# A change to a kernel

A Trainium2 kernel in raw Bass. Each change is traced through the code before it is run; then its result is given, and at the end why.

## The inputs

From the reference program:

~~~python
kernel_name = 'mk_seq_postln_d1_jaxref_r8_d602ba'
_drawn_inputs = setup_inputs
def setup_inputs(seed: int=0):
    np.random.seed(seed)
    _w = jnp.asarray
    def _L0_attn_setup():
        import jax, jax.numpy as jnp
        import numpy as np
        DIM = 128
        N_HEADS = 16
        B, T = (2, 256)
        key = jax.random.key(seed)
        ks = jax.random.split(key, 9)
        s = 1.0 / np.sqrt(DIM)
        return {'x': jax.random.normal(ks[0], (B, T, DIM), dtype=jnp.float32), 'Wq': jax.random.normal(ks[1], (DIM, DIM), dtype=jnp.float32) * s, 'bq': jnp.zeros((DIM,), dtype=jnp.float32), 'Wk': jax.random.normal(ks[2], (DIM, DIM), dtype=jnp.float32) * s, 'bk': jnp.zeros((DIM,), dtype=jnp.float32), 'Wv': jax.random.normal(ks[3], (DIM, DIM), dtype=jnp.float32) * s, 'bv': jnp.zeros((DIM,), dtype=jnp.float32), 'Wo': jax.random.normal(ks[4], (DIM, DIM), dtype=jnp.float32) * s, 'bo': jnp.zeros((DIM,), dtype=jnp.float32)}
    _L0_attn_in = _L0_attn_setup()
    def _L0_ffn_setup():
        import jax, jax.numpy as jnp
        import numpy as np
        B, S, D, E, F = (2, 128, 128, 14, 256)
        key = jax.random.key(seed)
        k0, k1, k2, k3 = jax.random.split(key, 4)
        h = jax.random.normal(k0, (B, S, D), jnp.float32)
        gate_w = jax.random.normal(k1, (E, D), jnp.float32) * 0.02
        w1 = jax.random.normal(k2, (E, D, F), jnp.float32) * (1.0 / np.sqrt(D).astype(np.float32))
        b1 = jnp.zeros((E, F), jnp.float32)
        w2 = jax.random.normal(k3, (E, F, D), jnp.float32) * (1.0 / np.sqrt(F).astype(np.float32))
        b2 = jnp.zeros((E, D), jnp.float32)
        return {'h': h, 'gate_w': gate_w, 'w1': w1, 'b1': b1, 'w2': w2, 'b2': b2}
    _L0_ffn_in = _L0_ffn_setup()
    _d = {'L0_attn_x': _L0_attn_in['x'], 'L0_attn_Wq': _L0_attn_in['Wq'], 'L0_attn_bq': _L0_attn_in['bq'], 'L0_attn_Wk': _L0_attn_in['Wk'], 'L0_attn_bk': _L0_attn_in['bk'], 'L0_attn_Wv': _L0_attn_in['Wv'], 'L0_attn_bv': _L0_attn_in['bv'], 'L0_attn_Wo': _L0_attn_in['Wo'], 'L0_attn_bo': _L0_attn_in['bo'], 'L0_ffn_gate_w': _L0_ffn_in['gate_w'], 'L0_ffn_w1': _L0_ffn_in['w1'], 'L0_ffn_b1': _L0_ffn_in['b1'], 'L0_ffn_w2': _L0_ffn_in['w2'], 'L0_ffn_b2': _L0_ffn_in['b2']}
    _x0 = _d['L0_attn_x']
    _d['L0_attn_x'] = jax.random.normal(jax.random.fold_in(jax.random.key(seed), 1), (8, 512, 128), dtype=_x0.dtype)
    del _x0
    return _d
def setup_inputs(seed=0):
    import zlib
    import numpy as np
    out = dict(_drawn_inputs(seed))
    spreads = {'L0_attn_bq': (0.0, 0.63),
     'L0_attn_bk': (0.0, 0.8),
     'L0_attn_bv': (0.0, 0.1),
     'L0_attn_bo': (0.0, 0.1),
     'L0_ffn_b1': (0.0, 0.348),
     'L0_ffn_b2': (0.0, 0.1)}
    factors = {}
    for name, (base, spread) in spreads.items():
        noise = np.random.default_rng([zlib.crc32(name.encode()), seed]).standard_normal(out[name].shape)
        drawn = base * np.exp(spread * noise) if base else spread * noise
        out[name] = jnp.asarray(drawn.astype(out[name].dtype))
    for name, factor in factors.items():
        out[name] = (out[name] * factor).astype(out[name].dtype)
    return out
~~~

## The kernel

This version passes the check below. Parts that the changes do not touch are left out, as marked.

~~~python
from contextlib import ExitStack
import concourse.bass as bass
from concourse import mybir
ALU = mybir.AluOpType
ACT = mybir.ActivationFunctionType
AX = mybir.AxisListType
F32 = mybir.dt.float32
F32R = mybir.dt.float32r
BF16 = mybir.dt.bfloat16
I32 = mybir.dt.int32
def post_ln_attention_moe(nc, x, xT, WqT, bq, WkT, bk, WvT, bv, WoT, bo, gateT, w1, b1T, w2, b2, out):
    B, T, D = x.shape
    P = 128
    H = 16
    HD = D // H
    NQ = T // P
    NG = H // 4
    E, _, F = w1.shape
    FC = F // P
    NTOK = B * T
    TILES = NTOK // P
    TOPK = 2
    REG = NTOK + P
    ROW = D + 4
    DUMP = E * REG
    STEP = 16
    LAG = 2
    LOOK = 4
    WR = 4
    B1_AT, W2_AT, B2_AT, WCOLS = F, F + FC, 2 * F + FC, 2 * F + FC + D
    FIN = 4
    NT = NTOK * TOPK // P + E - 1
    KNOWN = B - 2
    FULL = 32
    assert FULL <= (KNOWN * T * TOPK - E * (P - 1)) // P
    SCALE = 1.0 / float(D) ** 0.5
    EPS = 1e-5
    NEG = -1e30
    NBANK = 10
    NUNIT = 5
    EB = NQ * E
    with ExitStack() as ctx:
        def sb(name, shape, dt=F32):
            return ctx.enter_context(nc.sbuf_tensor(name, shape, dt))
        def sem(name):
            return ctx.enter_context(nc.semaphore(name))
        dq = nc.dram_tensor("dq", [H, HD, 8, T], BF16).ap()
        dk = nc.dram_tensor("dk", [2, H, HD, 8, T], BF16).ap()
        xs_dram = nc.dram_tensor("xs_dram", [DUMP + P, ROW], F32).ap()
        o_dram = nc.dram_tensor("o_dram", [TOPK * NTOK, D], F32).ap()
        ident = sb("ident", [P, P])
# ... lines 52 to 57 left out
        DG = D + E
# ... lines 59 to 73 left out
        kst = sb("kst", [P, NG, 2, 2, T], BF16)
# ... lines 75 to 79 left out
        TB = T // 32
# ... lines 81 to 93 left out
        x1s = [[sb(f"x1_{parity}_{choice}", [P, NQ, ROW]) for choice in ("first", "second")]
               for parity in ("even", "odd")]
# ... lines 96 to 118 left out
        rest = sb("rest", [P, 1])
        tabs_i = sb("tabs_i", [P, E], I32)
        first_free = sb("first_free", [1, E], I32)
        tile_no = sb("tile_no", [P, 1])
        tile_tab = sb("tile_tab", [P, 2])
        tile_ei = [sb(n, [2, P], I32) for n in ("tiles_first", "tiles_rest")]
        pad = sb("pad", [P, ROW])
        gw = sb("gw", [P, 6, TILES])
        xs = sb("xs", [P, STEP, ROW])
        xsT = sb("xsT", [P, 2, P])
        w_cur = sb("w_cur", [P, WR, WCOLS])
        hT_sb = sb("hT_sb", [P, 2, F])
        PICK = 8
        PICKS = ((0, 1, 2), (0, 2), (0, 4), (0,))
        PICK_OF = {("q", 1): (0, 0), ("q", 2): (1, 3), ("q", 3): (3, 4), ("k", 1): (0, 2), ("k", 2): (2, 1), ("k", 3): (3, 0)}
        picks = probs[:].rearrange("p u h t -> p (u h t)").bitcast(BF16)[:, 0:len(PICKS) * (PICK + 2 * P)].rearrange(
            "p (n x) -> p n x", n=len(PICKS))
        k_ones = sb("k_ones", [P, 1])
        y_sb = probs[:, 0, 0, 0:STEP * D].rearrange("p (n d) -> p n d", d=D)
        diag = probs[:].rearrange("p u h t -> p (u h t)")[:, STEP * D:(STEP + B * TOPK * NQ) * D].rearrange(
            "p (q k i w) -> p q k i w", q=B, k=TOPK, i=NQ)
# ... lines 140 to 146 left out
        psum = ctx.enter_context(nc.psum_tensor("psum", [P, 8, T], F32))
# ... lines 148 to 151 left out
        S = {n: sem(n) for n in """
# ... lines 153 to 167 left out
        ITEMS = ("m", "ot", "q", "k", "va", "vb", "on", "woa", "wob", "rk")
        filled = {n: sem(n + "_filled") for n in ITEMS if n not in ("ot", "on")}
        drained = {n: sem(n + "_drained") for n in ITEMS if n not in ("q", "k")}
# ... lines 171 to 177 left out
        MISC = {
# ... lines 179 to 181 left out
        PART_STEP = 2
        UNIT_AT = {1: 0, 3: 1, 5: 2, 7: 3, 9: 4}
        UNIT_PARTS = ([(0, 3, 0)], [(1, 3, 0)], [(0, 2, 0), (0, 0, 3 * P)], [(1, 2, 0), (1, 0, 3 * P)],
                      [(0, 1, 0), (1, 1, 2 * P)])
        M_AT = 3
        PV_AT = {6: (0,), 7: (1,), 9: (3, 2)}
        PV_MASKS = {0: 4, 1: 4, 3: 5, 2: 6}
        OT_AT = 0
        FOLD_AT = {0: 0, 3: 1, 6: 2}
        SHARED_AT = {(1, 4): "woa", (1, 6): "wob", (3, 9): "rk"}
        STATS_AT = {(1, 5): (0, 1), (1, 7): (2, 3)}
        AGGR_AT = (1, 8)
        LOGITS_AT = (2, 2)
        LN_AT = {(2, 6): (0, 1), (2, 8): (2, 3)}
        TOP_AT = {(2, 4): (0,), (2, 6): (1,), (2, 8): (2,), (3, 1): (3,), (3, 2): (4,), (3, 4): (5,), (3, 6): (6,)}
        RANK_AT = {(0, 1): (0,), (0, 3): (1,), (0, 5): (2,)}
        NTOP = 13
        LAST = {
# ... lines 200 to 207 left out
        TABLE_AT = ((2, 6), (3, 2), (3, 6), (3, 7))
        BIAS_AT = (0, 3)
        SCATTER_AT = {(0, 1): (0, 1), (1, 0): (2,), (1, 1): (3,), (2, 0): (4, 5), (2, 1): (6, 7)}
        def live(b):
            return 0 <= b < B
        def closing(b):
            return b == B - 1
        def misc_of(b):
            return LAST["misc"] if closing(b) else MISC
        def ahead(b, c, n):
            return b + (c + n) // NG, (c + n) % NG
        def owner(b, c, item):
            if item == "m":
                bb, cc = ahead(b, c, 1)
                return bb, cc, bb * NG + cc
            bb = b + {"q": 1, "k": 2, "va": 0, "vb": 0}.get(item, -1)
            return bb, None, bb
        ORDER = sorted(MISC)
        def before(b, c, k):
            n = ORDER.index((3, 9) if misc_of(b)[c, k] == "rk" else (c, k))
            bb = b
            for _ in range(3 * len(ORDER)):
                n -= 1
                if n < 0:
                    n, bb = len(ORDER) - 1, bb - 1
                item = MISC[ORDER[n]]
                ob, _, count = owner(bb, ORDER[n][0], item)
                if live(ob):
                    return item, count + 1
            return None
        def batches(body):
            for b in range(-1, B + 1):
                body(b, b % 2)
        def lookup(engine, row, top, j):
            at = j if j < FULL else j - FULL
            _, found = nc.values_load_multi_w_load_instructions(
                tile_ei[j >= FULL][row:row + 1, at:at + LOOK], engines=(engine,), min_val=0, max_val=top,
                skip_runtime_bounds_check_because="the table's entries are clamped as they are made")
            return found
        def y_bank(j):
            return psum[:, 4 + (j % 2 if j < FULL else j % 4), 0:D]
        TAIL = {
            "pe": {(0, 5): (0, 1), (0, 7): (2,), (0, 9): (3,), (1, 0): (4, 5), (1, 4): (6,),
                   (1, 6): (7, 8, 9, 10, 11)},
            "act": {(0, 5): (0, 1, 2, 3), (1, 0): (4, 5), (1, 4): (6, 7, 8), (2, 4): (9, 10), (3, 2): (11,)},
            "dve": {(0, 9): (4,), (1, 1): (5, 6), (1, 5): (7,), (1, 9): (8,), (2, 5): (9,), (2, 9): (10,),
                    (3, 3): (11,), (3, 7): (12,)}}
        DVE_AHEAD = 4
        SPREADS = ((0, 1), (2, 3), (4, 5), (6,), (7,))
        POOL_ADDS = {0: 0, 2: 0, 4: 1}
        TAIL_STEPS = {"pe": 12, "act": 12, "dve": 13}
        TABLE_STEP = 13
        TAKE_STEP = 16
        OUT_AHEAD = 4
        OUT_FIRST = 9
        FIRST_STEPS = 16
        TAB_STEPS = 13
        DIAG_FROM = 14
        def tile_live(j, count=NT):
            return 0 <= j < count
        def seg(g, j):
            h = g % 2
            at = {0: h * T, 1: 2 * T + h * T, 3: 2 * T + h * T + 3 * P, 2: 4 * T + h * 2 * P}[j]
            return at, T - P * j
        def pad_rows(eng, engine, first, end):
            eng.wait_ge(S["free_known"], 1)
            _, rows = nc.values_load_multi_w_load_instructions(
                first_free[0:1, first:end], engines=(engine,), min_val=0, max_val=DUMP,
                skip_runtime_bounds_check_because="a region holds every token and a tile more")
            for row in rows:
                eng.dma_start(xs_dram[bass.ds(row, P), :], pad[:]).then_inc(S["padded"], 16)
        block = ctx.enter_context(nc.Block())
        @block.sync
        def _(sp):
# ... lines 282 to 288 left out
            def load_weights():
                sp.dma_start(xTv_sb[:], xT[0]).then_inc(S["xTv_loaded"], 16)
                sp.dma_start(wv_sb[:, 0:D], WvT).then_inc(S["weights_loaded"], 16)
            def load_wo():
                for g in range(4):
                    for dst, src in ((wo_sb[32 * g:32 * g + 32, 0:D], WoT), (bv_sb[32 * g:32 * g + 32, :], bv)):
                        sp.dma_start(dst, src.rearrange("(c g d) n -> g c (d n)", c=NG, g=4)[g]
                                     ).then_inc(S["wo_loaded"], 16)
                sp.dma_start(bo_bc[:], bo.to_broadcast([P, D])).then_inc(S["wo_loaded"], 16)
            def load_biases():
                sp.dma_start(b1_sb[:], b1T).then_inc(S["experts_loaded"], 16)
                sp.dma_start(experts[:, :, B2_AT:WCOLS],
                             b2.to_broadcast([P, E * D]).rearrange("p (e d) -> p e d", e=E)
                             ).then_inc(S["experts_loaded"], 16)
            def load_experts(part):
                if part == 0:
                    sp.dma_start(experts[:, :, 0:F], w1.rearrange("e d f -> d e f")).then_inc(S["experts_loaded"], 16)
                else:
                    ch = part - 1
                    sp.dma_start(experts[:, :, W2_AT + P * ch:W2_AT + P * ch + D],
                                 w2.rearrange("e (c p) d -> c p e d", c=FC)[ch]).then_inc(S["experts_loaded"], 16)
            def load_stacks(b, c, odd):
                if b == 0 and c == 0:
                    return
                if not (b == 0):
                    sp.wait_ge(S["st_filled"], (b - 1) * NBANK * NG + (c + 1) * NBANK)
                sp.wait_ge(S["k_stored"], (b + 1) * 48)
                for h in range(2):
# ... lines 317 to 322 left out
            def store_part(b, name, n, odd):
                d = (dq if name == "q" else dk[odd]).rearrange("h d r t -> (h d) r t")
                if name == "q":
                    rows = {1: d[:, 0:3], 2: d[:, 3:6:2], 3: d[:, 4:5]}[n]
                else:
                    rows = {1: d[:, 2:5], 2: d[:, 1:6:4], 3: d[:, 0:1]}[n]
                sp.wait_ge(S[name + "_parts"], 3 * b + n)
                first = 4 * HD if b == 0 else 0
                sp.dma_start(rows[first:P], part[f"{name}_{n}"][first:P, :].unsqueeze(1).to_broadcast(
                    [P - first, rows.shape[1], T])).then_inc(S[name + "_stored"], 16)
            def store_parts(b, name, odd):
                if name == "q" or not (b == 1):
                    for cc in range(NG):
                        taken = b if name == "q" else b - 1
                        if cc == 0:
                            taken = taken - 1
                        if not (taken == 0):
                            sp.wait_ge(qk_loaded[cc], taken * 48)
                for n in (1, 2, 3):
                    store_part(b, name, n, odd)
            def load_tiles(first, end):
                for j in range(first, end):
                    if (j - first) % LOOK == 0:
                        found = lookup(mybir.EngineType.SP, 1, DUMP, j)
                    if j >= STEP:
                        sp.wait_ge(y_scattered[j % STEP], 16 * (j // STEP))
                    sp.dma_start(xs[:, j % STEP, :], xs_dram[bass.ds(found[(j - first) % LOOK], P), :]
                                 ).then_inc(xs_loaded[j % STEP], 16)
# ... lines 351 to 408 left out
            def load_results(q, rows, loaded):
                per = TOPK * len(rows)
                sp.dma_start(fin_o[:, q, rows[0]:rows[-1] + 1, :, :].rearrange("p i k d -> p (i k) d"),
                             o_dram[q * T * TOPK:(q + 1) * T * TOPK, :].rearrange("(p r) d -> p r d", p=P)
                             [:, TOPK * rows[0]:TOPK * rows[0] + per, :]).then_inc(loaded, 16)
            def store_results(q, rows):
                sp.dma_start(out[q].rearrange("(i p) d -> p i d", p=P)[:, rows[0]:rows[-1] + 1, :],
                             xr[:, q * T:(q + 1) * T].rearrange("p (i d) -> p i d", i=NQ)[:, rows[0]:rows[-1] + 1, :]
                             ).then_inc(out_stored, 16)
# ... lines 418 to 479 left out
            def reciprocal_spread(b):
                pool.wait_ge(S["aggr_ready"], NQ * (b + 1))
                pool.tensor_scalar(vpe[:], mv[:, :, 1], EPS, None, ALU.add).then_inc(S["vpe_ready"], 1)
                pool.tensor_scalar(moff[:], mv[:, :, 0], -1.0, None, ALU.mult).then_inc(S["moff_link"], 1)
                pool.wait_ge(S["vpe_ready"], b + 1)
                pool.tensor_tensor(rstd[:], vpe[:], mhalf[:], ALU.pow).then_inc(S["rstd_ready"], 1)
                pool.wait_ge(S["rstd_ready"], b + 1)
                pool.wait_ge(S["moff_link"], b + 1)
                pool.tensor_tensor(moff[:], moff[:], rstd[:], ALU.mult).then_inc(S["moff_ready"], 1)
# ... lines 489 to 521 left out
            def add_bias(b):
                pool.wait_ge(S["x_loaded"], 16 * (b + 1))
                if not (b == 0):
                    pool.wait_ge(drained["wob"], b)
                else:
                    pool.wait_ge(S["bo_folded"], 2)
                pool.tensor_tensor(xbo[:], xb[:], bo_bc[:].unsqueeze(1).to_broadcast([P, NQ, D]),
                                   ALU.add).then_inc(S["xbo_ready"], 1)
            def place_ids(b, odd):
                if not (b < 2):
                    pool.wait_ge(scattered[odd], (b - odd) * (NQ * TOPK * 8))
                if not (b == 0):
                    pool.wait_ge(S["slot_ready"], b)
                for k in range(TOPK):
                    pool.tensor_copy(x1s[odd][k][:, :, D:D + 1].bitcast(I32), slot[:, k, :].unsqueeze(2)
                                     ).then_inc(S["x1_ids"], 1)
                pool.wait_ge(S["x1_ids"], TOPK * (b + 1))
                pool.tensor_scalar(slot[:], slot[:], float(T * TOPK), None, ALU.add).then_inc(S["slot_ready"], 1)
            def send_rows(b, c, p, odd):
                at = LAST["scatter"] if closing(b) else SCATTER_AT
                if (c, p) in at and live(b - 2):
                    send(b - 2, odd, at[c, p])
            def send(b, odd, these):
                if 0 in these:
                    pool.wait_ge(S["pos_ready"], b + 1)
                    pool.wait_ge(S["x1_ids"], TOPK * (b + 1))
                    pool.wait_ge(S["x1b_ready"], b + 1)
                for n in these:
                    k, i = n // NQ, n % NQ
                    pool.indirect_dma_start(
                        xs_dram, bass.IndirectOffsetOnAxis(pos[:, odd, k, i:i + 1], 0), x1s[odd][k][:, i, :], None,
                        bounds_check=DUMP - 1).then_inc(scattered[odd], 16)
            def put_out(first, end):
                for j in range(first, end):
                    u = j % STEP
                    pool.wait_ge(S["y_copied"], j + 1)
                    pool.indirect_dma_start(
                        o_dram, bass.IndirectOffsetOnAxis(xs[:, u, D:D + 1].bitcast(I32), 0), y_sb[:, u, :], None,
                        bounds_check=TOPK * NTOK - 1, oob_is_err=False).then_inc(y_scattered[u], 16)
# ... lines 561 to 563 left out
            def add_rows(q):
                pool.wait_ge(S["clipped"], q + 1)
                rows = xr[:, q * T:(q + 1) * T]
                pool.tensor_tensor(rows, rows, fin[:, q % FIN, :], ALU.add).then_inc(S["residual_pool"], 1)
# ... lines 568 to 587 left out
        def _(act):
            def exp_bank(b, c, k):
                n = (b * NG + c) * NBANK + k
                act.wait_ge(S["st_filled"], n + 1)
                if k == 0 and not (b * NG + c < 2):
                    act.wait_ge(S["pv_filled"], b * NG + c - 1)
                p, kk = k // 5, k % 5
                act.activation(probs[:, c % 2, p, kk * T:(kk + 1) * T], ps_t[:, k % 2, :], ACT.Exp,
                               scale=SCALE).then_inc(S["exp_done"], 1)
            def take_part(b, name, n, bank):
                if n == 1:
                    act.wait_ge(filled[name], b + 1)
                    if b == 0:
                        act.wait_ge(S["const_loaded"], 64)
                    else:
                        act.wait_ge(S[name + "_stored"], b * 48)
                else:
                    act.wait_ge(S[name + "_left"], 2 * b + n - 1)
                act.activation(part[f"{name}_{n}"][:], bank, ACT.Identity,
                               bias=(bq_sb if name == "q" else bk_sb)[:, 0:1]).then_inc(S[name + "_parts"], 1)
            def keep_values(b, item, odd):
                first = 0 if item == "va" else 2
                halves = ps_m[:, 0:2 * DG].rearrange("p (i w) -> p i w", i=2)
                act.wait_ge(filled[item], b + 1)
                if b == 0:
                    act.wait_ge(S["const_ready"], 4)
                act.activation(vst[:, first:first + 2, :, 0:HD],
                               halves[:, :, 0:D].rearrange("p i (h d) -> p i h d", d=HD), ACT.Copy)
                act.activation(x_lg[:, odd, first:first + 2, :], halves[:, :, D:DG], ACT.Copy
                               ).then_inc(drained[item], 1)
            def layernorm_rows(b, rows, odd):
                if not (b < 2):
                    act.wait_ge(scattered[odd], (b - odd) * (NQ * TOPK * 8))
                    act.wait_ge(S["xr_copied"], 16 * (b - 1))
                act.wait_ge(S["moff_ready"], b + 1)
                for i in rows:
                    act.activation(x1s[odd][0][:, i, 0:D], y[:, i, :], ACT.Identity, bias=moff[:, i:i + 1],
                                   scale=rstd[:, i:i + 1]).then_inc(S["x1_ready"], 1)
            def body(b, odd):
                for c in range(NG):
                    for k in range(NBANK):
                        if k == M_AT + 1 and live(owner(b, c, "m")[0]):
                            _, oc, n = owner(b, c, "m")
                            act.wait_ge(filled["m"], n + 1)
                            if not (n < 2):
                                act.wait_ge(S["m_rows"], 32 * (n - 1))
                            act.activation(nmpart[:, oc % 2, :], ps_o[0:32, 0:P], ACT.Copy).then_inc(drained["m"], 1)
                        if k == M_AT + (1 if b == -1 else 3) and live(owner(b, c, "m")[0]):
                            _, oc, n = owner(b, c, "m")
                            act.wait_ge(drained["m"], n + 1)
                            for row in range(2):
                                act.dma_start(qst[6 + row:P:64, oc, :, :].rearrange("h e (i q) -> h e i q", i=NQ),
# ... lines 640 to 668 left out
            act.wait_ge(S["picks_ready"], 2 + sum(len(rows) for rows in PICKS) + 4)
            for e in range(2):
                act.wait_ge(S["picked"], 1 + e)
                act.activation(kst[0:64, 0, 0, e, :], psum[0:64, 5 + e, :], ACT.Identity, bias=k_ones[0:64, 0:1]
                               ).then_inc(S["stacked_act"], 1)
            act.wait_ge(S["picked"], 4)
            act.activation(qst[:, 0, 1, :], ps_t[:, 0, :], ACT.Copy).then_inc(S["stacked_act"], 1)
            def step(j):
                if tile_live(j):
                    u = j % STEP
                    act.wait_ge(S["xsT_filled"], j + 1)
                    if j >= 2:
                        act.wait_ge(S["h_filled"], j - 1)
                    act.activation(xsT[:, u % 2, :], psum[:, u % 2, 0:P], ACT.Copy).then_inc(S["xsT_copied"], 1)
                j -= 1
                if tile_live(j):
                    u = j % STEP
                    act.wait_ge(S["h_filled"], j + 1)
                    if j >= 2:
                        act.wait_ge(S["y_filled"], j - 1)
                    for ch in range(FC):
                        last = act.activation(hT_sb[:, u % 2, P * ch:P * ch + P], psum[:, 2 + u % 2, P * ch:P * ch + P],
                                              ACT.Gelu, bias=w_cur[:, u % WR, B1_AT + ch:B1_AT + ch + 1])
                    last.then_inc(S["gelu_done"], 1)
            batches(body)
            act.wait_ge(S["top_link"], NTOP * B)
            act.activation(lgm[:], lgm[:], ACT.Exp).then_inc(S["gate_exp"], 1)
            act.activation(dm[:], dm[:], ACT.Exp).then_inc(S["gate_exp"], 1)
            def diagonal(n):
                q, k, i = n // (TOPK * NQ), n // NQ % TOPK, n % NQ
                act.activation(diag[:, q, k, i, :], ident[:], ACT.Copy,
                               scale=gw[:, 4 + k, q * NQ + i:q * NQ + i + 1]).then_inc(S["diag_ready"], 1)
            for j in range(TAIL_STEPS["act"], NT + 1):
                step(j)
                if j == DIAG_FROM:
                    act.wait_ge(S["gate_link"], 8)
                if DIAG_FROM <= j < DIAG_FROM + B * TOPK * NQ:
                    diagonal(j - DIAG_FROM)
            for q in range(B):
                act.wait_ge(S["fin_off"], 1 + [q in these for these in SPREADS].index(True))
                for n in range(NQ):
                    rows = xr[:, q * T + P * n:q * T + P * n + P]
                    last = act.activation(rows, rows, ACT.Identity, bias=fin_off[:, q % 4, n:n + 1],
                                          scale=fin_rs[:, q % 4, n:n + 1])
                    if n % 2:
                        last.then_inc(S["fin_ready"], 1)
        @block.tensor
        def _(pe):
            def score_unit(b, c, u):
# ... lines 718 to 728 left out
                for h in range(2):
# ... lines 730 to 740 left out
                    pe.matmul(diag_blocks, bident[:], bmask[:, 0:diag_blocks.shape[1], :],
                              start=False, stop=True, skip_group_check=True).then_inc(S["s_filled"], 1)
            def score_bank(b, c, k):
                n = (b * NG + c) * NBANK + k
# ... lines 745 to 749 left out
                for g in (2 * pair, 2 * pair + 1):
                    for j in range(NQ):
                        at, w = seg(g, j)
                        if at // T == kk:
                            last = pe.matmul(ps_t[:, k % 2, at % T:at % T + w],
                                             kst[:, c, g % 2, pair, P * j:P * j + P],
                                             qst[:, c, pair, P * j:T], start=True, stop=True)
                last.then_inc(S["st_filled"], 1)
            def pv(b, c, tiles):
                n = b * NG + c
                pe.wait_ge(S["masked"], 6 * n + max(PV_MASKS[j] for j in tiles))
                if 0 in tiles:
                    pe.wait_ge(drained["vb"], b + 1)
                    if live(ahead(b, c, 2)[0]):
                        pe.wait_ge(drained["m"], n + 3)
                    else:
                        pe.wait_ge(drained["ot"], n)
                for j in tiles:
                    for g in range(4):
# ... lines 769 to 772 left out
                if 2 in tiles:
                    last.then_inc(S["pv_filled"], 1)
            def turn_maxima(b, c):
                n = b * NG + c
                pe.wait_ge(S["m_split"], n + 1)
                if not (n < 3):
                    pe.wait_ge(drained["ot"], n - 2)
                pe.matmul(ps_o[:, 0:P], nmq[:, c % 2, :], bident[:], start=True,
                          stop=True, skip_group_check=True).then_inc(filled["m"], 1)
            def project(b, name, bank):
                if b == 0:
                    pe.wait_ge(S["const_loaded"], 64)
                pe.wait_ge(S["xT_loaded"], 16 * (b + 1))
                pe.matmul(bank, (wq_sb if name == "q" else wk_sb)[:], xT_sb[:], start=True, stop=True,
                          skip_group_check=True).then_inc(filled[name], 1)
            def take_off(b, name, n, bank):
                if b == 0:
                    pe.wait_ge(S["masks_ready"], 2)
                pe.wait_ge(S[name + "_parts"], 3 * b + n)
                pe.matmul(bank, nident[:], part[f"{name}_{n}"][:], start=False, stop=True, skip_group_check=True
                          ).then_inc(S[name + "_left"], 1)
            def shared(b, c, k, item, odd):
# ... lines 795 to 822 left out
                if item == "rk":
# ... lines 824 to 828 left out
                    for i in range(NQ):
# ... lines 830 to 832 left out
                        last = pe.matmul(ps_m[:, EB:EB + E], ones[:], hotb[:, i, :], start=False, stop=(i == NQ - 1),
                                         skip_group_check=True)
                last.then_inc(filled[item], 1)
            def body(b, odd):
                for c in range(NG):
# ... lines 838 to 870 left out
            def turn_table(n):
                if n == 0:
                    pe.wait_ge(drained["rk"], B - 1)
                    pe.wait_ge(S["first_link"], FIRST_STEPS)
                else:
                    pe.wait_ge(drained["rk"], B)
                    pe.wait_ge(S["tab_link"], TAB_STEPS)
                pe.transpose(ps_m[0:2, 0:P], tile_tab[:], ident[:]).then_inc(S["tab_T"], 1)
            def centre_gate():
                pe.wait_ge(S["gate_loaded"], 16)
                pe.wait_ge(S["const_ready"], 1)
                pe.matmul(psum[:, 3, 0:E], mean_w[:], gate_sb[:], start=True, stop=True).then_inc(S["bias_means"], 1)
            def fold(part):
                if part == 0:
                    pe.wait_ge(drained["vb"], 1)
                    pe.wait_ge(S["wo_loaded"], 16 * 9)
                    pe.transpose(ps_m[:, 0:P], wo_sb[:, 0:D], ident[:])
                    pe.transpose(ps_m[:, P:2 * P], bo_bc[:], ident[:]).then_inc(S["w_turned"], 1)
                if part == 1:
                    pe.wait_ge(S["w_turned_out"], 1)
                    pe.wait_ge(S["gate_centred"], 1)
                    for n in range(2):
                        last = pe.matmul(ps_m[:, E * n:E * n + E], turned_w[:, n, :], wv_sb[:, D:DG],
                                         start=True, stop=True)
                    last.then_inc(S["gate_folded"], 1)
                if part == 2:
                    pe.wait_ge(S["wo_gated"], 1)
                    pe.wait_ge(S["lg_copied"], 1)
                    pe.wait_ge(S["bv_widened"], 1)
                    pe.matmul(ps_m[:, 0:DG], bv_wide[:], wo_sb[:], start=True, stop=True).then_inc(S["bias_means"], 1)
            def step(j):
                if tile_live(j):
                    r = j % STEP
                    pe.wait_ge(xs_loaded[r], 16 * (j // STEP + 1))
                    if j >= 2:
                        pe.wait_ge(S["xsT_copied"], j - 1)
                    else:
                        pe.wait_ge(S["s_reduced"], NUNIT * NG * B)
                        pe.wait_ge(S["experts_loaded"], 16 * 5)
                    pe.transpose(psum[:, r % 2, 0:P], xs[:, r, 0:D], ident[:]).then_inc(S["xsT_filled"], 1)
                j -= 1
                if tile_live(j):
                    u = j % STEP
                    pe.wait_ge(S["xsT_copied"], j + 1)
                    pe.wait_ge(S["w_copied"], j + 1)
                    if j >= 2:
                        pe.wait_ge(S["gelu_done"], j - 1)
                    for ch in range(FC):
                        last = pe.matmul(psum[:, 2 + u % 2, P * ch:P * ch + P], w_cur[:, u % WR, P * ch:P * ch + P],
                                         xsT[:, u % 2, :], start=True, stop=True)
                    last.then_inc(S["h_filled"], 1)
                j -= 1
                if tile_live(j):
                    u = j % STEP
                    pe.wait_ge(S["gelu_done"], j + 1)
                    if j < 2:
                        pe.wait_ge(S["exp_done"], NBANK * NG * B)
                    elif j < FULL + 2:
                        pe.wait_ge(S["y_copied"], j - 1)
                    elif j == FULL + 2:
                        pe.wait_ge(drained["ot"], NG * B)
                    elif j == FULL + 3:
                        pe.wait_ge(S["tables_ready"], 2)
                    if j >= FULL + 4:
                        pe.wait_ge(S["y_copied"], j - 3)
                    for ch in range(FC):
                        last = pe.matmul(y_bank(j), hT_sb[:, u % 2, P * ch:P * ch + P],
                                         w_cur[:, u % WR, W2_AT + P * ch:W2_AT + P * ch + D],
                                         start=(ch == 0), stop=(ch == FC - 1))
                    last.then_inc(S["y_filled"], 1)
            project(0, "k", ps_t[:, 0, :])
            project(0, "q", ps_m)
            def pick(name, n, e, bank):
                pe.wait_ge(S[name + "_parts"], n)
                which, row = PICK_OF[name, n]
                return pe.matmul(bank, picks[:, which, PICK + P * e - row:PICK + P * e - row + P],
                                 part[f"{name}_{n}"][:], start=(n == 1), stop=(n == 3))
# ... lines 948 to 954 left out
                pick("q", n, 0, psum[:, 2, :])
            centre_gate()
            for e in range(2):
                pick("k", 3, e, psum[:, 5 + e, :]).then_inc(S["picked"], 1)
            pick("q", 3, 0, psum[:, 2, :]).then_inc(S["picked"], 1)
            for n in (1, 2, 3):
                last = pick("q", n, 1, ps_t[:, 0, :])
            last.then_inc(S["picked"], 1)
            batches(body)
            for j in range(TAIL_STEPS["pe"], NT + LAG):
                if j == TABLE_STEP:
                    turn_table(1)
                step(j)
            pe.wait_ge(S["xr_copied"], 16 * B)
            pe.wait_ge(S["xsT_copied"], NT)
            pe.wait_ge(S["gelu_done"], NT)
            for q in range(B):
                if q == 4:
                    pe.wait_ge(S["y_copied"], NT)
                if q in (4, 6):
                    tile = NT - 4 if q == 4 else NT - 1
                    pe.wait_ge(y_scattered[tile % STEP], 16 * (tile // STEP + 1))
                for n in range(NQ):
                    pe.matmul(psum[:, q, P * n:P * n + P], ident[:], xr[:, q * T + P * n:q * T + P * n + P],
                              start=(n == 0), stop=False, skip_group_check=True)
            pe.wait_ge(S["diag_ready"], B * TOPK * NQ)
            for q in range(B):
                pe.wait_ge(o_loaded[q], 16)
                for n in range(NQ):
                    if (q, n) == (0, 2):
                        pe.wait_ge(o_loaded_rest, 16)
                    for k in range(TOPK):
                        last = pe.matmul(psum[:, q, P * n:P * n + P], diag[:, q, k, n, :], fin_o[:, q, n, k, :],
                                         start=False, stop=(k == TOPK - 1), skip_group_check=True)
                last.then_inc(S["summed"], 1)
        @block.vector
        def _(dve):
            def linker(s, base):
                n = [0]
                def link(ins):
                    n[0] += 1
                    ins.then_inc(s, 1)
                    dve.wait_ge(s, base + n[0])
                return link
# ... lines 999 to 1008 left out
            for h in range(2):
                dve.memset(kst[64 * h:64 * h + 64, :, 1 - h, :, :], 0.0).then_inc(S["st_zeroed"], 1)
            dve.memset(nmq[:], 0.0)
            dve.memset(ones[:], 1.0).then_inc(S["const_ready"], 1)
# ... lines 1013 to 1017 left out
            dve.wait_ge(S["bias_means"], 1)
            dve.tensor_tensor(wv_sb[:, D:DG], gate_sb[:], psum[:, 3, 0:E], ALU.subtract).then_inc(S["gate_centred"], 1)
            dve.wait_ge(S["picks_ready"], 2 + sum(len(rows) for rows in PICKS) + 4)
            dve.wait_ge(S["picked"], 1)
            dve.tensor_scalar(kst[64:P, 0, 1, 0, :], psum[64:P, 5, :], k_ones[64:P, 0:1], None, ALU.add
                              ).then_inc(S["stacked_dve"], 1)
            dve.wait_ge(S["picked"], 3)
            dve.tensor_copy(qst[:, 0, 0, :], psum[:, 2, :]).then_inc(S["stacked_dve"], 1)
            dve.wait_ge(S["picked"], 2)
            dve.tensor_scalar(kst[64:P, 0, 1, 1, :], psum[64:P, 6, :], k_ones[64:P, 0:1], None, ALU.add
# ... lines 1028 to 1074 left out
            def split_maxima(b, c):
                n = b * NG + c
                if not (n < 2):
                    dve.wait_ge(filled["m"], n - 1)
                dve.wait_ge(S["s_reduced"], NUNIT * (n + 1))
                dve.tensor_copy(nmq[:, c % 2, 0:16], nmax[:, c, :]).then_inc(S["m_high"], 1)
                dve.wait_ge(S["m_high"], n + 1)
                dve.tensor_tensor(nmq[:, c % 2, 16:32], nmax[:, c, :], nmq[:, c % 2, 0:16], ALU.subtract
                                  ).then_inc(S["m_split"], 1)
            def last_bias():
                dve.wait_ge(S["x_loaded"], 16 * B)
                dve.wait_ge(drained["wob"], B - 1)
                dve.tensor_tensor(xbo[:], xb[:], bo_bc[:].unsqueeze(1).to_broadcast([P, NQ, D]),
                                  ALU.add).then_inc(S["xbo_ready"], 1)
            def statistics(b, rows):
                dve.wait_ge(drained["woa" if rows[0] == 0 else "wob"], b + 1)
                for i in rows:
                    dve.bn_stats(st[:, i, :], y[:, i, :]).then_inc(S["stats_ready"], 1)
            def aggregates(b):
                for i in range(NQ):
                    dve.wait_ge(S["stats_ready"], NQ * b + i + 1)
                    dve.bn_aggr(mv[:, i, :], st[:, i, :]).then_inc(S["aggr_ready"], 1)
# ... lines 1097 to 1119 left out
            def logits_offset(b):
                dve.wait_ge(S["lg_link"], 4 * b + 2)
                dve.tensor_tensor(y_lg[:], y_lg[:], bo_lg[:].unsqueeze(1).to_broadcast([P, NQ, E]), ALU.add
                                  ).then_inc(S["lg_link"], 1)
            def logits(b):
                dve.wait_ge(S["lg_link"], 4 * b + 3)
                dve.wait_ge(S["rstd_ready"], b + 1)
                dve.tensor_tensor(lg[:], y_lg[:], bc(rstd[:]), ALU.mult).then_inc(S["lg_link"], 1)
            def bc(a):
                return a.unsqueeze(2).to_broadcast([P, NQ, E])
            def top_wait(b, n):
                dve.wait_ge(S["top_link"], NTOP * b + n)
# ... lines 1132 to 1164 left out
            def counts():
                return dve.tensor_tensor(tabs[:, 0, :], nxt[:], reg0[:], ALU.subtract)
            def tiles(table, last_part):
                rows_of, tiles_of = tabs[:, 0, :], tabs[:, 1, :]
                table(dve.tensor_scalar(rows_of, rows_of, 1.0 / P, last_part - 0.5 + 1.0 / 512, ALU.mult, ALU.add))
                table(dve.tensor_copy(tabs_i[:], rows_of))
                table(dve.tensor_copy(tiles_of, tabs_i[:]))
            def entries(table):
                passed, moved, upto, step_to = (tabs[:, n, :] for n in range(4))
                table(dve.tensor_scalar(passed, upto, tile_no[:, 0:1], None, ALU.is_le))
                table(dve.tensor_tensor(moved, passed, step_to, ALU.mult))
                table(dve.tensor_reduce(tile_tab[:], tabs[:, 0:2, :], AX.X, ALU.add))
            def clamps(table):
                table(dve.tensor_scalar(tile_tab[:, 0:1], tile_tab[:, 0:1], float(E - 1), float(WCOLS), ALU.min,
                                        ALU.mult))
                table(dve.tensor_scalar(tile_tab[:, 1:2], tile_tab[:, 1:2], float(DUMP), None, ALU.min))
            def first_table(part):
                tiles_of, upto, step_to = (tabs[:, n, :] for n in range(1, 4))
                if part == 0:
                    dve.wait_ge(S["iota_ready"], 8)
                    dve.wait_ge(drained["rk"], KNOWN)
                    dve.memset(unit[:], 1.0).then_inc(S["first_link"], 1)
                    counts().then_inc(S["first_link"], 1)
# ... lines 1188 to 1207 left out
            def second_table():
                dve.wait_ge(drained["rk"], B)
                dve.tensor_copy(first_free[:], nxt[0:1, :]).then_inc(S["free_known"], 1)
                table = linker(S["tab_link"], 0)
# ... lines 1212 to 1222 left out
            def take_table(n):
                dve.wait_ge(S["tab_T"], n + 1)
                dve.tensor_copy(tile_ei[n][:], ps_m[0:2, 0:P]).then_inc(S["tables_ready"], 1)
                dve.wait_ge(S["tables_ready"], n + 1)
            found = {}
            def step(j):
                if j == 0:
                    dve.wait_ge(S["bias_placed"], 1)
                    dve.wait_ge(S["experts_loaded"], 16 * 5)
                y_of = j - WR
                if tile_live(y_of):
                    if y_of == 0:
                        dve.wait_ge(S["pv_filled"], NG * B - 1)
                    dve.wait_ge(S["y_filled"], y_of + 1)
                    dve.tensor_tensor(y_sb[:, y_of % STEP, :], y_bank(y_of), w_cur[:, y_of % WR, B2_AT:WCOLS], ALU.add
                                      ).then_inc(S["y_copied"], 1)
                if tile_live(j):
                    if (j if j < FULL else j - FULL) % LOOK == 0:
                        found[j // LOOK] = lookup(mybir.EngineType.DVE, 0, (E - 1) * WCOLS, j)
                    if j >= WR:
                        dve.wait_ge(S["y_copied"], j - WR + 1)
                    dve.tensor_copy(w_cur[:, j % WR, :],
                                    experts[:].rearrange("p e f -> p (e f)")[:, bass.ds(found[j // LOOK][j % LOOK], WCOLS)]
                                    ).then_inc(S["w_copied"], 1)
            def gates():
                dve.wait_ge(S["gate_exp"], 2)
                gate = linker(S["gate_link"], 0)
                g = lambda n: gw[:, n, :]
                gate(dve.tensor_reduce(g(0), lgm[:].rearrange("p (t e) -> p t e", e=E), AX.X, ALU.add))
                gate(dve.reciprocal(g(1), g(0)))
                gate(dve.tensor_tensor(g(2), dm[:], g(1), ALU.mult))
                gate(dve.tensor_tensor(g(0), g(1), g(2), ALU.add))
                gate(dve.tensor_scalar(g(0), g(0), 1e-10, None, ALU.max))
                gate(dve.reciprocal(g(3), g(0)))
                gate(dve.tensor_tensor(g(4), g(1), g(3), ALU.mult))
                gate(dve.tensor_tensor(g(5), g(2), g(3), ALU.mult))
# ... lines 1259 to 1272 left out
            def body(b, odd):
                for c in range(NG):
                    if b == B - 2 and c == 1:
                        dve.wait_ge(S["experts_loaded"], 16 * 5)
                        dve.tensor_copy(experts[:, :, B1_AT:W2_AT], b1_sb[:]).then_inc(S["bias_placed"], 1)
                    sb_, sc_ = ahead(b, c, 2)
                    for k in range(NBANK):
# ... lines 1280 to 1357 left out
_NAMES = ['x', 'xT', 'WqT', 'bq', 'WkT', 'bk', 'WvT', 'bv', 'WoT', 'bo', 'gateT', 'w1', 'b1T', 'w2', 'b2']
def kernel(**inputs):
# ... lines 1360 to 1376 left out
    for name in _NAMES:
        v = _np.ascontiguousarray(laid[name])
        arrays[f"in_{name}"] = v
        args.append(nc.dram_tensor(f"in_{name}", v.shape, _mybir.dt.from_np(v.dtype), kind="ExternalInput").ap())
    out = nc.dram_tensor("out", laid['x'].shape, F32, kind="ExternalOutput").ap()
# ... lines 1382 to 1385 left out
~~~

## The check

Each version is built for the chip and then run in the instruction-level simulator with its race detector on. The run must end, and the outputs must be finite and agree with the reference within bounds. A version can fail by a data race, a semaphore race, a deadlock, NaN or inf, wrong values, a read of memory that it has not written, or a refusal by the build. The simulator fills memory that was never written with NaN and refuses most reads of bytes that still belong to an earlier tile.

## Change 1, to the kernel above

~~~diff
--- before.py
+++ after.py
@@ -24,9 +24,11 @@
     ROW = D + 4
     DUMP = E * REG
     STEP = 16
-    LAG = 2
+    HLAG, YLAG = 2, 4
+    RING = 4
     LOOK = 4
-    WR = 4
+    WR = 8
+    ADD_LAG = 4
     B1_AT, W2_AT, B2_AT, WCOLS = F, F + FC, 2 * F + FC, 2 * F + FC + D
     FIN = 4
     NT = NTOK * TOPK // P + E - 1
@@ -125,9 +127,9 @@
         pad = sb("pad", [P, ROW])
         gw = sb("gw", [P, 6, TILES])
         xs = sb("xs", [P, STEP, ROW])
-        xsT = sb("xsT", [P, 2, P])
-        w_cur = sb("w_cur", [P, WR, WCOLS])
-        hT_sb = sb("hT_sb", [P, 2, F])
+        xsT = sb("xsT", [P, RING, P])
+        w_cur = sb("w_cur", [P, WR // 2, WCOLS])
+        hT_sb = sb("hT_sb", [P, RING, F])
         PICK = 8
         PICKS = ((0, 1, 2), (0, 2), (0, 4), (0,))
         PICK_OF = {("q", 1): (0, 0), ("q", 2): (1, 3), ("q", 3): (3, 4), ("k", 1): (0, 2), ("k", 2): (2, 1), ("k", 3): (3, 0)}
@@ -244,8 +246,18 @@
                 tile_ei[j >= FULL][row:row + 1, at:at + LOOK], engines=(engine,), min_val=0, max_val=top,
                 skip_runtime_bounds_check_because="the table's entries are clamped as they are made")
             return found
+        w_more = kst[:].rearrange("p c h e t -> p (c h e t)").bitcast(F32)[:, 0:WR // 2 * WCOLS].rearrange(
+            "p (n w) -> p n w", w=WCOLS)
+        def expert(j):
+            n = j % WR
+            return w_cur[:, n, :] if n < WR // 2 else w_more[:, n - WR // 2, :]
         def y_bank(j):
             return psum[:, 4 + (j % 2 if j < FULL else j % 4), 0:D]
+        def lags(engine, j):
+            return (1, 2) if j < TAIL_STEPS[engine] else (HLAG, YLAG)
+        def late(engine, j, n):
+            first = j - lags(engine, j)[n]
+            return first if j < TAIL_STEPS[engine] or first >= TAIL_STEPS[engine] - (1, 2)[n] else -1
         TAIL = {
             "pe": {(0, 5): (0, 1), (0, 7): (2,), (0, 9): (3,), (1, 0): (4, 5), (1, 4): (6,),
                    (1, 6): (7, 8, 9, 10, 11)},
@@ -675,20 +687,18 @@
             act.activation(qst[:, 0, 1, :], ps_t[:, 0, :], ACT.Copy).then_inc(S["stacked_act"], 1)
             def step(j):
                 if tile_live(j):
-                    u = j % STEP
                     act.wait_ge(S["xsT_filled"], j + 1)
-                    if j >= 2:
-                        act.wait_ge(S["h_filled"], j - 1)
-                    act.activation(xsT[:, u % 2, :], psum[:, u % 2, 0:P], ACT.Copy).then_inc(S["xsT_copied"], 1)
-                j -= 1
+                    if j >= RING:
+                        act.wait_ge(S["h_filled"], j - RING + 1)
+                    act.activation(xsT[:, j % RING, :], psum[:, j % 2, 0:P], ACT.Copy).then_inc(S["xsT_copied"], 1)
+                j = late("act", j, 0)
                 if tile_live(j):
-                    u = j % STEP
                     act.wait_ge(S["h_filled"], j + 1)
-                    if j >= 2:
-                        act.wait_ge(S["y_filled"], j - 1)
+                    if j >= RING:
+                        act.wait_ge(S["y_filled"], j - RING + 1)
                     for ch in range(FC):
-                        last = act.activation(hT_sb[:, u % 2, P * ch:P * ch + P], psum[:, 2 + u % 2, P * ch:P * ch + P],
-                                              ACT.Gelu, bias=w_cur[:, u % WR, B1_AT + ch:B1_AT + ch + 1])
+                        last = act.activation(hT_sb[:, j % RING, P * ch:P * ch + P], psum[:, 2 + j % 2, P * ch:P * ch + P],
+                                              ACT.Gelu, bias=expert(j)[:, B1_AT + ch:B1_AT + ch + 1])
                     last.then_inc(S["gelu_done"], 1)
             batches(body)
             act.wait_ge(S["top_link"], NTOP * B)
@@ -698,7 +708,7 @@
                 q, k, i = n // (TOPK * NQ), n // NQ % TOPK, n % NQ
                 act.activation(diag[:, q, k, i, :], ident[:], ACT.Copy,
                                scale=gw[:, 4 + k, q * NQ + i:q * NQ + i + 1]).then_inc(S["diag_ready"], 1)
-            for j in range(TAIL_STEPS["act"], NT + 1):
+            for j in range(TAIL_STEPS["act"], NT + HLAG):
                 step(j)
                 if j == DIAG_FROM:
                     act.wait_ge(S["gate_link"], 8)
@@ -899,6 +909,7 @@
                     pe.wait_ge(S["bv_widened"], 1)
                     pe.matmul(ps_m[:, 0:DG], bv_wide[:], wo_sb[:], start=True, stop=True).then_inc(S["bias_means"], 1)
             def step(j):
+                first, second = late("pe", j, 0), late("pe", j, 1)
                 if tile_live(j):
                     r = j % STEP
                     pe.wait_ge(xs_loaded[r], 16 * (j // STEP + 1))
@@ -907,35 +918,31 @@
                     else:
                         pe.wait_ge(S["s_reduced"], NUNIT * NG * B)
                         pe.wait_ge(S["experts_loaded"], 16 * 5)
-                    pe.transpose(psum[:, r % 2, 0:P], xs[:, r, 0:D], ident[:]).then_inc(S["xsT_filled"], 1)
-                j -= 1
-                if tile_live(j):
-                    u = j % STEP
-                    pe.wait_ge(S["xsT_copied"], j + 1)
-                    pe.wait_ge(S["w_copied"], j + 1)
-                    if j >= 2:
-                        pe.wait_ge(S["gelu_done"], j - 1)
+                    pe.transpose(psum[:, j % 2, 0:P], xs[:, r, 0:D], ident[:]).then_inc(S["xsT_filled"], 1)
+                if tile_live(first):
+                    pe.wait_ge(S["xsT_copied"], first + 1)
+                    pe.wait_ge(S["w_copied"], first + 1)
+                    if first >= 2:
+                        pe.wait_ge(S["gelu_done"], first - 1)
                     for ch in range(FC):
-                        last = pe.matmul(psum[:, 2 + u % 2, P * ch:P * ch + P], w_cur[:, u % WR, P * ch:P * ch + P],
-                                         xsT[:, u % 2, :], start=True, stop=True)
+                        last = pe.matmul(psum[:, 2 + first % 2, P * ch:P * ch + P], expert(first)[:, P * ch:P * ch + P],
+                                         xsT[:, first % RING, :], start=True, stop=True)
                     last.then_inc(S["h_filled"], 1)
-                j -= 1
-                if tile_live(j):
-                    u = j % STEP
-                    pe.wait_ge(S["gelu_done"], j + 1)
-                    if j < 2:
+                if tile_live(second):
+                    pe.wait_ge(S["gelu_done"], second + 1)
+                    if second < 2:
                         pe.wait_ge(S["exp_done"], NBANK * NG * B)
-                    elif j < FULL + 2:
-                        pe.wait_ge(S["y_copied"], j - 1)
-                    elif j == FULL + 2:
+                    elif second < FULL + 2:
+                        pe.wait_ge(S["y_copied"], second - 1)
+                    elif second == FULL + 2:
                         pe.wait_ge(drained["ot"], NG * B)
-                    elif j == FULL + 3:
+                    elif second == FULL + 3:
                         pe.wait_ge(S["tables_ready"], 2)
-                    if j >= FULL + 4:
-                        pe.wait_ge(S["y_copied"], j - 3)
+                    if second >= FULL + 4:
+                        pe.wait_ge(S["y_copied"], second - 3)
                     for ch in range(FC):
-                        last = pe.matmul(y_bank(j), hT_sb[:, u % 2, P * ch:P * ch + P],
-                                         w_cur[:, u % WR, W2_AT + P * ch:W2_AT + P * ch + D],
+                        last = pe.matmul(y_bank(second), hT_sb[:, second % RING, P * ch:P * ch + P],
+                                         expert(second)[:, W2_AT + P * ch:W2_AT + P * ch + D],
                                          start=(ch == 0), stop=(ch == FC - 1))
                     last.then_inc(S["y_filled"], 1)
             project(0, "k", ps_t[:, 0, :])
@@ -961,7 +968,7 @@
                 last = pick("q", n, 1, ps_t[:, 0, :])
             last.then_inc(S["picked"], 1)
             batches(body)
-            for j in range(TAIL_STEPS["pe"], NT + LAG):
+            for j in range(TAIL_STEPS["pe"], NT + YLAG):
                 if j == TABLE_STEP:
                     turn_table(1)
                 step(j)
@@ -1229,19 +1236,21 @@
                 if j == 0:
                     dve.wait_ge(S["bias_placed"], 1)
                     dve.wait_ge(S["experts_loaded"], 16 * 5)
-                y_of = j - WR
-                if tile_live(y_of):
+                y_of = j - (ADD_LAG if j < TAIL_STEPS["dve"] else WR)
+                if tile_live(y_of) and (j < TAIL_STEPS["dve"] or y_of >= TAIL_STEPS["dve"] - ADD_LAG):
                     if y_of == 0:
                         dve.wait_ge(S["pv_filled"], NG * B - 1)
                     dve.wait_ge(S["y_filled"], y_of + 1)
-                    dve.tensor_tensor(y_sb[:, y_of % STEP, :], y_bank(y_of), w_cur[:, y_of % WR, B2_AT:WCOLS], ALU.add
+                    dve.tensor_tensor(y_sb[:, y_of % STEP, :], y_bank(y_of), expert(y_of)[:, B2_AT:WCOLS], ALU.add
                                       ).then_inc(S["y_copied"], 1)
                 if tile_live(j):
                     if (j if j < FULL else j - FULL) % LOOK == 0:
                         found[j // LOOK] = lookup(mybir.EngineType.DVE, 0, (E - 1) * WCOLS, j)
                     if j >= WR:
                         dve.wait_ge(S["y_copied"], j - WR + 1)
-                    dve.tensor_copy(w_cur[:, j % WR, :],
+                    if j == WR // 2:
+                        dve.wait_ge(S["st_filled"], NBANK * NG * B)
+                    dve.tensor_copy(expert(j),
                                     experts[:].rearrange("p e f -> p (e f)")[:, bass.ds(found[j // LOOK][j % LOOK], WCOLS)]
                                     ).then_inc(S["w_copied"], 1)
             def gates():
~~~

### Trace

1. The diff, in order.
 - Constants: LAG goes; HLAG=2, YLAG=4, RING=4 and ADD_LAG=4 arrive; WR goes 4→8.
 - SBUF: `xsT` and `hT_sb` go from 2 to 4 slots; `w_cur` keeps 4 slots (WR // 2).
 - `w_more` is a float32 view of `kst`; `expert(j)` chooses the slot; `lags` and `late` choose tiles.
 - ACT step: ring slots, new waits on `h_filled` and `y_filled`, loop end NT+HLAG.
 - PE step: h and y tiles from `late`, loop end NT+YLAG.
 - DVE step: the add lags 4 in the body and 8 afterwards; new wait on `st_filled` at j=4.

2. Sizes. B=8, T=512, D=128, E=14, F=256, so NT=64+13=77 and WCOLS=512+2+128=642. `kst` is [P,4,2,2,512] BF16, 8192 elements or 16384 bytes per partition. `w_more` takes 4*642=2568 floats, 10272 bytes, so it fits and starts at element 0. The float32 matmul operands, the ACT bias column and the DVE output all lie in SBUF with 4-byte elements at multiples of 4 bytes, as the operand alignment rule of the Trainium skill's SBUF page asks. Growth is 1 KiB for `xsT` and 2 KiB for `hT_sb`. The total cannot be formed because allocations are left out.

3. Does the PE hand-over between lags skip or repeat a tile? Body steps end at 11 with lags (1,2): transpose 11, h 10, y 9. Step 12: first=10 is below 11, second=8 is below 10, both become -1. Step 13: first=11 runs, second=9 gives -1. Step 14: h 12, y 10. The last j is 80: y 76; h 76 is at j=78. Steps 0 and 1 give negative numbers that `tile_live` rejects. Each tile occurs once.

4. ACT hand-over: step 11 does copy 11 and gelu 10; step 12 yields first=10, below 11, so none; step 13 gives gelu 11; step 78 gives gelu 76. The loop to NT+HLAG ends at 78. Diagonals need j=14..77 and still get all 64.

5. DVE hand-over: step 12 adds tile 8. Steps 13 to 16 have y_of=5..8, below 9, skipped. Step 17 adds 9. Tile 76 needs j=84. The driving loop is in the part of `body` and after it that is left out, so its end is not guessed at.

6. Can `xsT[j % 4]` be overwritten early? ACT writes tile 4 after `h_filled` ≥ 1, which is tile 0's matmul. At j=20 it waits for 17, tile 16. For the bank, transpose j waits for `xsT_copied` ≥ j-1, tile j-2 copied, same bank j%2. Closed.

7. Can `hT_sb` be? Gelu 4 waits for `y_filled` ≥ 1. The h bank 2+first%2 is guarded by `gelu_done` ≥ first-1, tile first-2. So the deeper SBUF rings do not loosen the two-bank PSUM rings.

8. y banks: second=32 waits for `y_copied` ≥ 31, so tile 30 has left bank 4. second=34 uses bank 6 after `drained["ot"]`; 35 uses bank 7 after `tables_ready` 2; 36 waits for 33, tile 32 out of bank 4. These waits name tiles, not steps, and survive the longer lag.

9. Weight slots: DVE writes expert(8) into slot 0 after `y_copied` ≥ 1. The add for tile 0 followed `y_filled` ≥ 1, which followed gelu 0 and its bias read as well as both matmuls. Step 16 waits for 9 and tiles 0..8 are counted. Step 17 adds 9 first, then waits for 10. No self-wait fails.

10. Who still uses `kst` when DVE writes expert(4)? Readers are PE scores. The new line `dve.wait_ge(S["st_filled"], NBANK * NG * B)` asks for 320, the last transposed score bank. In the same step y_of=0 has waited for `y_filled` ≥ 1, and PE issued y 0 in b=8 after all scores; the Trainium skill's TensorE page says matmuls complete in program order. That also covers `score_unit` reads, whose lines are partly left out, since transpose 0 waits for `s_reduced` 160. DMA writers into `kst` were necessarily awaited before PE read the stacks; `load_stacks` is partly left out. The DVE's own early writes to `kst` lie far back behind these waits.

11. Are w_more bytes written before being read? PE h waits for `w_copied` ≥ first+1; gelu reads the bias after `h_filled`, and the add is on DVE after `y_filled`, which follows it. Yes. Whether a late buffer such as `fin` is another view of `kst` is in lines left out; the printed final reads follow `gelu_done` NT, `y_copied` NT or the scatters.

12. Cycle at steady state? PE step j needs copy j-2 (ACT step j-2), gelu j-4 (ACT step j-2), and, while second < `FULL` + 2, y_copied for tile j-6, which is DVE step j+2. DVE step j+2 needs y j-6, PE step j-2, and slot reuse of the same tile. ACT step j needs transpose j, h j-2 (PE step j) and y j-6. Each dependence points to earlier work.

13. Cycle at the hand-over? y 11 (PE step 15) needs `y_copied` 10, DVE step 17, which needs y 9 from PE step 11. `turn_table(1)` at PE step 13 now follows only y 9 instead of y 10. DVE steps 13 to 16 need no add, and 17 needs only y 9, so DVE reaches at least as far as step 14, its former reach, and passes TAKE_STEP 16 once the table is turned. ACT's `gate_link` wait after step 14 has gelu 12 behind it. PE step 16 can run with copy 14 done, y 12 follows, and DVE reaches step 20, against 17 before. `gates` has at least its old room.

14. Output ring: `y_sb[j % 16]` reuse hangs on `y_scattered` → `xs_loaded` → transpose → `y_filled` → add. SP loading tile j needs tile j-16 added at DVE step j-8, whose w copy needs no xs load, so 16 slots suffice against a lag of 8. Pool waits per tile on `y_copied`; during the DVE gap tiles 0..8 are available, matching OUT_FIRST=9.

15. At the end PE waits for `xsT_copied` and `gelu_done` 77 before banks 0..3, and for `y_copied` 77 before banks 4..7. The counts are all reached if the unseen DVE loop runs to NT+WR.

16. Weighing: no printed line gives a fault. The riskiest new access is the DVE copy into `kst` through `w_more` at j=4, closed by the `st_filled` wait and the `y_filled` wait before it. Residual risk lies in the unseen DVE loop bound, unseen aliases of `kst` and 3 KiB of extra SBUF. The forecast is a pass.

Verdict before the run: it passes the check (chance of passing: 82 in 100).

### Result

The version passed the check. It also gave the right result on a Trainium2 chip.

## Why change 1 passed

A near version failed with a data race:

~~~text
PsumBankConflict: PSUM bank conflict (core 0): PE WRITE(psum) and the earlier DVE READ(psum) both use PSUM bank 4, partitions 0-31, and nothing orders them: the earlier instruction is DVE instruction #687 and engine PE is only synchronized with DVE instructions through #683.
Prior Instruction I-9633 : DVE TensorTensor wait:S[y_filled]>=1 out=[dt.float32@probs_set:[[10240, 128], [1, 128]]] in=[dt.float32@psum_set+2048:[[4096, 128], [1, 128]], dt.float32@w_cur_set+514:[[2568, 128], [1, 128]]] op=AluOpType.add  update:S[y_copied]++1
[cut]
~~~

From that version to this one (the hunks that bear on the fault; 3 others are left out):

~~~diff
--- before.py
+++ after.py
@@ -253,10 +253,5 @@
             return w_cur[:, n, :] if n < WR // 2 else w_more[:, n - WR // 2, :]
         def y_bank(j):
-            return psum[:, 4 + j % 2, D * (j // 2 % 2):D * (j // 2 % 2) + D]
-        def turn_bank(j):
-            return psum[:, j % 2, P * (j // 2 % 2):P * (j // 2 % 2) + P]
-        def h_bank(j, ch):
-            at = F * (j // 2 % 2) + P * ch
-            return psum[:, 2 + j % 2, at:at + P]
+            return psum[:, 4 + (j % 2 if j < FULL else j % 4), 0:D]
         def lags(engine, j):
             return (1, 2) if j < TAIL_STEPS[engine] else (HLAG, YLAG)
@@ -938,6 +933,12 @@
                     if second < 2:
                         pe.wait_ge(S["exp_done"], NBANK * NG * B)
-                    if second >= RING:
-                        pe.wait_ge(S["y_copied"], second - RING + 1)
+                    elif second < FULL + 2:
+                        pe.wait_ge(S["y_copied"], second - 1)
+                    elif second == FULL + 2:
+                        pe.wait_ge(drained["ot"], NG * B)
+                    elif second == FULL + 3:
+                        pe.wait_ge(S["tables_ready"], 2)
+                    if second >= FULL + 4:
+                        pe.wait_ge(S["y_copied"], second - 3)
                     for ch in range(FC):
                         last = pe.matmul(y_bank(second), hT_sb[:, second % RING, P * ch:P * ch + P],
~~~

The easiest thing to break is a PSUM bank shared by two tiles in flight. In this version the SBUF rings are four deep, but `y_bank` alternates only banks 4 and 5 for j < `FULL`. PE may rewrite a bank only after `pe.wait_ge(S["y_copied"], second - 1)`: for second=2 that is `y_copied` ≥ 1, so tile 0's add has finished.

The near version put tiles 0 and 2 in different 128-column ranges of bank 4 and waited only from `second >= RING`. Tile 2 therefore had no `y_copied` wait. At PE step 4 the `w_copied` wait for first=3 reaches only DVE's weight copy 3, and the add of tile 0 comes in DVE step 4. The message names that read: `y_filled` ≥ 1, `psum_set+2048`, which is 4*512, bank 4. The PE write is likely tile 2, since its instruction is not printed.

The deciding rule is in the Trainium skill's PSUM page: two engines must be ordered by bank × quadrant, and disjoint columns still collide. The message applies the same rule. Elsewhere the wait for `st_filled` ≥ 320, together with the `y_filled` wait, orders DVE's writes into `w_more` after PE's score reads. The near version was not run on a chip.

The trace in hindsight. The forecast was right. Step 8 decided the place the near version broke. It worked tiles 32, 34, 35 and 36 and did not take the first trip, second=2, but its statement that the waits name tiles covers it; steps 6 and 7 close the transpose and h banks in the same way. The pass settles, for the simulator and for the chip run, the doubts left in steps 5 and 15 about the DVE loop's end, the unseen `kst` aliases, and the 3 KiB of growth. Steps 5, 10, 11, 14 and 15 rested partly on left-out lines: the DVE driving loop, `load_stacks` and `score_unit`, possible `kst` views, and the driver of `put_out`.

To carry over. When SBUF rings behind a PE pipeline are deepened, check each PSUM write's wait against the last tile that used the same bank and quadrant. Placing tiles in different columns of that bank does not permit a looser wait.
